# A change to a kernel

A Trainium2 kernel in raw Bass. Each change is traced through the code before it is run; then its result is given, and at the end why.

## The inputs

From the reference program:

~~~python
kernel_name = 'mk_flamingo_gated_d2_seqx_r8_1e4a97'
~~~

The reference program's inputs, by name, type and shape:

~~~text
x: float32 [16, 256, 128]
ctx_1024: float32 [16, 64, 128]
mask_BxS2_if1: int32 [16, 64]
mask_BxS2_ik0: int32 [16, 64]
g_xattn: float32 [2]
g_ffn: float32 [2]
L0_xattn_Wq: float32 [128, 128]
L0_xattn_Wk: float32 [128, 128]
L0_xattn_Wv: float32 [128, 128]
L0_xattn_Wo: float32 [128, 128]
L0_ffn_wqkv: float32 [2, 128, 1536]
L0_ffn_q_scale: float32 [2, 64]
L0_ffn_k_scale: float32 [2, 64]
L0_ffn_wo: float32 [2, 512, 128]
L0_ffn_ln_g: float32 [2, 128]
L0_ffn_ln_b: float32 [2, 128]
L0_ffn_w1: float32 [2, 128, 682]
L0_ffn_b1: float32 [2, 682]
L0_ffn_w2: float32 [2, 341, 128]
L0_ffn_b2: float32 [2, 128]
L1_xattn_Wq: float32 [128, 128]
L1_xattn_bq: float32 [128]
L1_xattn_Wk: float32 [128, 128]
L1_xattn_bk: float32 [128]
L1_xattn_Wv: float32 [128, 128]
L1_xattn_bv: float32 [128]
L1_xattn_Wfc: float32 [128, 128]
L1_xattn_bfc: float32 [128]
L1_ffn_router_w: float32 [8, 128]
L1_ffn_w1: float32 [128, 1536]
L1_ffn_w2: float32 [1536, 128]
~~~

## The kernel

This version passes the check below. Parts that the changes do not touch are left out, as marked.

~~~python
from contextlib import ExitStack
import numpy as np
import concourse.bass as bass
from concourse import mybir
F32 = mybir.dt.float32
F32R = mybir.dt.float32r
BF16 = mybir.dt.bfloat16
I32 = mybir.dt.int32
U32 = mybir.dt.uint32
ALU = mybir.AluOpType
ACT = mybir.ActivationFunctionType
AX_X = mybir.AxisListType.X
P = 128
D = 128
B, S, SC = 16, 256, 64
T = B * S // P
UPS = S // P
# ... lines 18 to 20 left out
LH, LD, WIN = 8, 64, 64
LP = LH // 2
INNER = LH * LD
# ... lines 24 to 29 left out
UNROLL = 4
# ... lines 31 to 33 left out
def position_tables():
    f = np.float32
    half = np.arange(0, LD, 2, dtype=f)
    inv = f(1.0) / np.power(f(10000.0), half / f(LD))
# ... lines 38 to 40 left out
    base = (half + f(0.4 * LD)) / f(1.4 * LD)
# ... lines 42 to 45 left out
    sgn = np.concatenate([-np.ones(LD // 2, f), np.ones(LD // 2, f)])
    c = np.stack([cos * sc * f(QK_SCALE), cos / sc], 1)
    s = np.stack([sin * sc * sgn * f(QK_SCALE), sin / sc * sgn], 1)
    lay = lambda a: a.reshape(UPS, P, 2, LD).transpose(1, 0, 2, 3).reshape(P, -1).astype(f)
    return lay(c), lay(s)
def constants():
# ... lines 52 to 62 left out
    iota = np.broadcast_to(np.arange(E, dtype=f), (P, E))
    c32 = np.concatenate([np.eye(P, dtype=f), own, half, iota, cos, sin, tri, causal], 1)
    x, q = p // WIN, p % WIN
    m = np.zeros((P, UPS, 2, WIN), f)
    k = np.arange(WIN)
    for u in range(UPS):
# ... lines 69 to 77 left out
def after(eng, sem, count):
    if count > 0:
        eng.wait_ge(sem, count)
# ... lines 81 to 83 left out
class Shared:
    def __init__(self, nc, a, out, ctx):
# ... lines 86 to 88 left out
        self.x, self.y, self.y2 = sb("x", T * D), sb("y", T * D), sb("y2", T * D)
# ... lines 90 to 93 left out
        o, nt = P, UPS * 2 * LD
# ... lines 95 to 100 left out
        self.cos_t, self.sin_t = c32[:, o:o + nt], c32[:, o + nt:o + 2 * nt]
        o += 2 * nt
        self.tri, self.causal = c32[:, o:o + P], c32[:, o + P:o + P + SC]
        self.ident16 = c16[:, 0:P]
        self.lmask = c16[:, P:].rearrange("p (u n) -> p u n", u=UPS)
# ... lines 106 to 119 left out
        self.wqkv, self.lwo = sb("wqkv", 3 * INNER), sb("lwo", LP * D)
        self.scl = sb("scl", 4 * LD)
# ... lines 122 to 129 left out
def tok(t, n):
    return t[:, D * n:D * n + D]
# ... lines 132 to 154 left out
def load_attention_weights(sp, g, l):
    a = g.a
    sp.dma_start(g.wqkv[:, :], a["L0_ffn_wqkv"][l]).then_inc(g.s_aw, 16)
    sp.dma_start(g.lwo[:, :].rearrange("p (c d) -> p c d", d=D), a["L0_ffn_wo"][l].rearrange("(c p) d -> p c d", p=P))\
        .then_inc(g.s_aw, 16)
    for i, name in enumerate(("L0_ffn_q_scale", "L0_ffn_k_scale")):
        v = a[name][l]
        sp.dma_start(g.scl[:, LD * i:LD * i + LD], v.partition_broadcast(P)).then_inc(g.s_aw, 16)
        lo = 2 * LD + LD * i
        sp.dma_start(g.scl[:, lo:lo + LD // 2], v[LD // 2:LD].partition_broadcast(P)).then_inc(g.s_aw, 16)
        sp.dma_start(g.scl[:, lo + LD // 2:lo + LD], v[0:LD // 2].partition_broadcast(P)).then_inc(g.s_aw, 16)
# ... lines 166 to 181 left out
class Norm:
# ... lines 183 to 190 left out
    def rstd(self, g, k, t):
        g.wait_ge(self.s_st, 2 * k + 2)
        after(g, self.s_nm, k - 1)
        g.tensor_scalar(t[:, 8:9], t[:, 7:8], 1e-5, None, ALU.add).then_inc(self.s_rs, 1)
        g.wait_ge(self.s_rs, 2 * k + 1)
        g.tensor_tensor(t[:, 9:10], t[:, 8:9], self.g.neg_half, ALU.pow).then_inc(self.s_rs, 1)
    def norm(self, v, k, t, dst, src):
        v.wait_ge(self.s_rs, 2 * k + 2)
        v.tensor_scalar(dst, src, t[:, 6:7], t[:, 9:10], ALU.subtract, ALU.mult).then_inc(self.s_nm, 1)
    def totals(self, k):
        return [(self.s_st, 2 * k), (self.s_rs, 2 * k), (self.s_nm, k)]
class Setup(Phase):
# ... lines 203 to 276 left out
    def small_parts(self, v, l):
        g = self.g
        for i in range(2):
            v.wait_ge(self.s_ks, 2 * l + i + 1)
            low, src = g.kT[l][HALF:P, B * SC * i:B * SC * i + B * SC], self.ps_k[i][HALF:P, :]
            if l:
                v.scalar_tensor_tensor(out=low, in0=src, scalar=g.bk[HALF:P, i:i + 1], in1=low, op0=ALU.add, op1=ALU.subtract)\
                    .then_inc(self.s_kl, 1)
            else:
                v.tensor_tensor(low, src, low, ALU.subtract).then_inc(self.s_kl, 1)
    def vector(self, v):
# ... lines 288 to 293 left out
        for n in range(B):
            v.wait_ge(self.s_vp, n + 1)
            v.tensor_tensor(tok(g.vall[0], n), self.ps_v[n % 4][:, 0:D], g.maskc[:, n:n + 1].broadcast_to([P, D]), ALU.mult)\
                .then_inc(self.s_ve, 1)
            v.tensor_tensor(tok(g.vall[1], n), self.ps_v[n % 4][:, D:2 * D], g.bv[:, :], ALU.add).then_inc(self.s_ve, 1)
            if n in (6, 12):
                self.small_parts(v, n // 12)
        for l in range(2):
            v.tensor_copy(self.maskf[l][:, :], self.maski[l][:, :]).then_inc(self.s_md, 1)
            v.wait_ge(self.s_md, 3 + 2 * l)
            v.tensor_scalar(g.padrow[l][HALF:HALF + 1, :], self.maskf[l][HALF:HALF + 1, :], 0.0, -1e10 * XD ** 0.5 if l else PADDED,
                            ALU.is_equal, ALU.mult).then_inc(self.s_md, 1)
# ... lines 306 to 310 left out
        v.tensor_tensor(kT, kT, self.maskf[1][:, :].unsqueeze(1).broadcast_to([P, 2, B * SC]), ALU.mult).then_inc(self.s_md, 1)
# ... lines 312 to 317 left out
class Cross(Phase):
    def __init__(self, g, first=None):
        super().__init__(g, "x")
        self.signals = first.signals if first else [g.sem(f"x_{i}") for i in (
            "z", "h", "hc", "q", "qc", "kb", "pr", "cr", "qr", "vb", "s", "e", "t", "tc", "o", "oc", "w", "up", "sm",
            "ot", "on", "nt", "nc")]
        self.s_z, self.s_h, self.s_hc, self.s_q, self.s_qc, self.s_kb, self.s_pr, self.s_cr, self.s_qr, self.s_vb, self.s_s, \
            self.s_e, self.s_t, self.s_tc, self.s_o, self.s_oc, self.s_w, self.s_up, self.s_sm, self.s_ot, self.s_on, \
            self.s_nt, self.s_nc = self.signals
        self.ln, self.ly = (first.ln, first.ly) if first else (Norm(g, "x_ln"), Norm(g, "x_ly"))
    def begin(self, l):
        self.room(l)
        self.st, self.st2, self.stat = self.many("st", 2, 16), self.many("st2", 2, 16), self.many("stat", 2, 2 * XH)
        self.h, self.hT = self.many("h", 2, D), self.many("hT", 2, D)
# ... lines 332 to 337 left out
        self.ps_s, self.ps_t = self.bank("ps_s", 2), self.bank("ps_t", 2)
        self.ps_x, self.ps_q, self.ps_o, self.ps_w = (self.bank(f"ps{i}") for i in range(4))
        self.close()
    def totals(self, l):
# ... lines 342 to 344 left out
        done += [(s, k) for s in (self.s_h, self.s_hc, self.s_q, self.s_qc, self.s_qr, self.s_s, self.s_e, self.s_t,
                                  self.s_tc, self.s_o, self.s_oc, self.s_w, self.s_up, self.s_ot, self.s_nt, self.s_nc)]
# ... lines 347 to 353 left out
    def tensor(self, pe, l):
        g, ps_s, ps_t, ps_o, ps_w = self.g, self.ps_s, self.ps_t, self.ps_o, self.ps_w
        for s in range(T + 9):
# ... lines 357 to 365 left out
            if 0 <= n < T:
                k = T * l + n
                pe.wait_ge(self.ln.s_nm, k + 1)
                after(pe, self.s_hc, k)
                pe.transpose(self.ps_x[:, 0:P], self.h[n % 2][:, :], g.ident).then_inc(self.s_h, 1)
            n = s - 3
            if 0 <= n < T:
                k = T * l + n
                pe.wait_ge(self.s_hc, k + 1)
                after(pe, self.s_qc, k)
                after(pe, self.s_qr, k)
                for i in range(2):
                    m = pe.matmul(self.ps_q[:, P * i:P * i + P], g.wq[l][:, P * i:P * i + P], self.hT[n % 2][:, :], start=True, stop=True)
                m.then_inc(self.s_q, 1)
            n = s - 7
            if 0 <= n < T:
                k = T * l + n
                pe.wait_ge(self.s_oc, k + 1)
# ... lines 384 to 387 left out
            if 0 <= n < T:
# ... lines 389 to 396 left out
                for i in range(2):
                    dst, at, half = ps_s[:, 512 * i:512 * i + 512], slice(512 * i, 512 * i + 512), slice(P * i, P * i + P)
                    pe.matmul(dst, self.qhh[n % 2][:, half], self.khl[b % 2][:, at], start=True, stop=False)
                    m = pe.matmul(dst, self.qlm[n % 2][0:rows, half], self.khm[b % 2][0:rows, at], start=False, stop=True)
                m.then_inc(self.s_s, 1)
# ... lines 402 to 408 left out
            if 0 <= n < T:
# ... lines 410 to 414 left out
                m.then_inc(self.s_t, 1)
            n = s - 6
            if 0 <= n < T:
# ... lines 418 to 421 left out
                for pair in range(XP):
                    r, j = divmod(pair, 4)
                    m = pe.matmul(ps_o[32 * j:32 * j + 32, P * r:P * r + P], self.vpair[b % 2][:, 32 * pair:32 * pair + 32],
                                  self.eT[n % 2][:, P * pair:P * pair + P], start=True, stop=True)
                m.then_inc(self.s_o, 1)
    def scalar(self, act, l):
        g, ps_o, ps_w = self.g, self.ps_o, self.ps_w
        for s in range(T + 9):
# ... lines 430 to 434 left out
            if 0 <= n < T:
# ... lines 436 to 438 left out
                act.activation(self.hT[n % 2][:, :], self.ps_x[:, 0:P], ACT.Copy).then_inc(self.s_hc, 1)
            n = s - 3
            if 0 <= n < T:
                k = T * l + n
                act.wait_ge(self.s_q, k + 1)
                after(act, self.s_s, k - 1)
                for i in range(2 if l else 1):
                    at = slice(P * i, P * i + P) if l else slice(0, 2 * P)
                    q = act.activation(self.qhh[n % 2][:, at], self.ps_q[:, at], ACT.Identity, bias=g.bq[:, i:i + 1] if l else 0.0)
                q.then_inc(self.s_qc, 1)
            n = s - 2
            if 0 <= n < T and n % 2 == 0:
                k, b = T * l + n, n // 2
                act.wait_ge(self.s_cr, 4 * (l + 1))
                after(act, self.s_s, k - 2)
                act.activation(self.khm[b % 2][HALF:HALF + 1, :].rearrange("p (h k) -> p h k", k=SC),
                               g.padrow[l][HALF:HALF + 1, SC * b:SC * b + SC].unsqueeze(1).broadcast_to([1, XH, SC]), ACT.Copy)\
                    .then_inc(self.s_pr, 1)
            n = s - 8
            if 0 <= n < T:
# ... lines 459 to 461 left out
                act.activation(self.onT[n % 2][:, :], ps_w[:, P:2 * P], ACT.Copy).then_inc(self.s_nc, 1)
            n = s - 5
            if 0 <= n < T:
                k = T * l + n
                act.wait_ge(self.s_t, k + 1)
                after(act, self.s_o, k - 1)
                act.activation(self.eT[n % 2][:, :], self.ps_t[:, :], ACT.Copy).then_inc(self.s_tc, 1)
            n = s - 6
            if 0 <= n < T:
                k = T * l + n
                act.wait_ge(self.s_o, k + 1)
                after(act, self.s_ot, k - 1)
                act.activation(self.od[n % 2][:, :], ps_o[:, 0:2 * P], ACT.Copy).then_inc(self.s_oc, 1)
    def vector(self, v, l):
        g, ps_s, ps_o, ps_w = self.g, self.ps_s, self.ps_o, self.ps_w
        for t in self.qlm:
            v.tensor_copy(t[HALF:P, :].rearrange("p (i t) -> p i t", i=2), g.tri[HALF:P, :].unsqueeze(1).broadcast_to([HALF, 2, P]))\
                .then_inc(self.s_cr, 1)
        for t in self.khm:
            v.tensor_copy(t[HALF:P, :].rearrange("p (h k) -> p h k", k=SC), g.causal[HALF:P, :].unsqueeze(1).broadcast_to([HALF, XH, SC]))\
                .then_inc(self.s_cr, 1)
        for s in range(T + (9 if l else 11)):
            n = s - 9
            if 0 <= n < T:
                v.wait_ge(self.s_w, T * l + n + 1)
                v.scalar_tensor_tensor(out=tok(g.x, n), in0=ps_w[:, 0:D], scalar=g.tg[:, l:l + 1], in1=tok(g.x, n),
                                       op0=ALU.mult, op1=ALU.add).then_inc(self.s_up, 1)
            n = s - 7
            if 0 <= n < T:
# ... lines 491 to 494 left out
                inv = self.stat[n % 2][:, XH:2 * XH].rearrange("p (r e) -> p r e", e=2)
                v.reciprocal(inv, o4[:, :, 16:18]).then_inc(self.s_on, 1)
                v.wait_ge(self.s_on, 2 * k + 1)
                v.tensor_tensor(self.on[n % 2][:, :].rearrange("p (r e d) -> p r e d", e=2, d=XD),
                                o4[:, :, 0:16].rearrange("p r (e d) -> p r e d", e=2),
                                inv.unsqueeze(3).broadcast_to([P, XP, 2, XD]), ALU.mult).then_inc(self.s_on, 1)
            n = s
            if 0 <= n < T:
                self.ln.stats(v, T * l + n, self.st[n % 2], tok(g.x, n))
            n = s - 1
            if 0 <= n < T:
                after(v, self.s_h, T * l + n - 1)
                self.ln.norm(v, T * l + n, self.st[n % 2], self.h[n % 2][:, :], tok(g.x, n))
            n = s - 3
            if 0 <= n < T:
                k = T * l + n
                v.wait_ge(self.s_qc, k + 1)
                after(v, self.s_s, k - 1)
                up = slice(0, HALF)
                if l:
                    for i in range(2):
                        at = slice(P * i, P * i + P)
                        q = v.scalar_tensor_tensor(out=self.qlm[n % 2][up, at], in0=self.ps_q[up, at], scalar=g.bq[up, i:i + 1],
                                                   in1=self.qhh[n % 2][up, at], op0=ALU.add, op1=ALU.subtract)
                else:
                    q = v.tensor_tensor(self.qlm[n % 2][up, :], self.ps_q[up, 0:2 * P], self.qhh[n % 2][up, :], ALU.subtract)
                q.then_inc(self.s_qr, 1)
            n = s - 11
            if not l and 0 <= n < T:
                self.ly.norm(v, n, self.st2[n % 2], tok(g.y, n), tok(g.x, n))
            n = s - 10
            if not l and 0 <= n < T:
                v.wait_ge(self.s_up, n + 1)
                self.ly.stats(v, n, self.st2[n % 2], tok(g.x, n))
            n = s - 4
            if 0 <= n < T:
                k = T * l + n
                v.wait_ge(self.s_s, k + 1)
                sc = ps_s[:, :].rearrange("p (h k) -> p h k", k=SC)
                v.tensor_reduce(self.stat[n % 2][:, 0:XH], sc, AX_X, ALU.max, negate=True).then_inc(self.s_sm, 1)
                v.wait_ge(self.s_sm, 2 * k + 1)
                after(v, self.s_t, k - 1)
                v.tensor_tensor(self.e[n % 2][:, :].rearrange("p (h k) -> p h k", k=SC), sc,
                                self.stat[n % 2][:, 0:XH].unsqueeze(2).broadcast_to([P, XH, SC]), ALU.add).then_inc(self.s_sm, 1)
    def gpsimd(self, p, l):
# ... lines 540 to 544 left out
        if l:
            for t in self.vpair:
                p.tensor_copy(t[:, :].rearrange("p (r c) -> p r c", c=32)[:, :, 16:18],
                              g.halves.unsqueeze(1).broadcast_to([P, XP, 2])).then_inc(self.s_z, 1)
            p.wait_ge(self.s_z, 6)
        for s in range(T + (4 if l else 10)):
# ... lines 551 to 554 left out
            if 0 <= n < T:
                self.ln.rstd(p, T * l + n, self.st[n % 2])
            n = s - 2
            if 0 <= n < T and n % 2 == 0:
                k, b = T * l + n, n // 2
                after(p, self.s_s, k - 2)
                for blk, rows in ((self.khl, P), (self.khm, HALF)):
                    src = g.kT[l][0:rows, :].rearrange("p (i n) -> p i n", i=2)[:, :, SC * b:SC * b + SC]
                    for i in range(2):
                        m = p.tensor_tensor(blk[b % 2][0:rows, 512 * i:512 * i + 512].rearrange("p (h k) -> p h k", k=SC),
                                            src[:, i, :].unsqueeze(1).broadcast_to([rows, XH // 2, SC]),
                                            g.own[0:rows, :].unsqueeze(2).broadcast_to([rows, XH // 2, SC]), ALU.mult)
# ... lines 567 to 569 left out
            if 0 <= n < T and n % 2 == 0:
                k, b = T * l + n, n // 2
                base = 3 * (T // 2) + 2 * b if l else 3 * b
                after(p, self.s_o, k - 2)
# ... lines 574 to 581 left out
                if not l:
                    p.tensor_tensor(self.vpair[b % 2][:, :].rearrange("p (r c) -> p r c", c=32)[:, :, 16:18],
                                    g.halves.unsqueeze(1).broadcast_to([P, XP, 2]),
                                    g.maskc[:, b:b + 1].unsqueeze(2).broadcast_to([P, XP, 2]), ALU.mult).then_inc(self.s_vb, 1)
def load_shifted(sp, h, s_d, src, n, k):
    r = n % UNROLL
# ... lines 588 to 591 left out
def landed(k):
    return (48 if k % 2 else 32) * (k // UNROLL + 1)
class Local(Phase):
    def __init__(self, g, first=None):
        super().__init__(g, "a")
        self.signals = first.signals if first else [g.sem(f"a_{i}") for i in (
            "tab", "z", "h", "hc", "vc", "t", "kc", "s", "en", "et", "o", "oc", "y", "yc", "qk", "v", "sq", "r", "ss", "n",
            "hr", "wh", "wr", "nq", "qc", "mx", "e", "ec")]
        self.s_tab, self.s_z, self.s_h, self.s_hc, self.s_vc, self.s_t, self.s_kc, self.s_s, self.s_en, self.s_et, self.s_o, \
            self.s_oc, self.s_y, self.s_yc, self.s_qk, self.s_v, self.s_sq, self.s_r, self.s_ss, self.s_n, self.s_hr, \
            self.s_wh, self.s_wr, self.s_nq, self.s_qc, self.s_mx, self.s_e, self.s_ec = self.signals
        self.s_d = first.s_d if first else [g.sem(f"a_d{i}") for i in range(UNROLL)]
        self.s_vx = first.s_vx if first else [g.sem(f"a_vx{i}") for i in range(4)]
    def begin(self, l):
        self.room(l)
        nt = UPS * 2 * LD
        self.rtab = self.sb("rtab", 2 * nt)
        self.h = self.many("h", UNROLL, D)
        self.hT, self.hTr = self.many("hT", UNROLL, D, F32R), self.many("hTr", UNROLL, D, F32R)
        self.wqh, self.wqr = self.sb("wqh", 3 * INNER, F32R), self.sb("wqr", 3 * INNER, F32R)
        self.sq = self.sb("sq", 2 * INNER)
        self.rot, self.rot2 = self.many("rot", 2, 2 * INNER), self.sb("rot2", 2 * INNER)
        self.stat = self.many("stat", 4, 64)
        self.qT = self.many("qT", 2, LP * P)
        self.kTr = self.many("kTr", 2, LP * S)
        self.vt, self.vx = self.many("vt", UNROLL, INNER), self.many("vx", 2, INNER)
        self.e, self.eT = self.many("e", 2, LP * 2 * P), self.many("eT", 2, LP * 2 * P)
        self.oT = self.many("oT", 2, INNER)
        self.ps_qk, self.ps_s, self.ps_t = self.bank("ps_qk", 2), self.bank("ps_s", 2), self.bank("ps_t", 2)
        self.ps_a, self.ps_b = self.bank("ps_a"), self.bank("ps_b")
        self.close()
    def totals(self, l):
        k = T * (l + 1)
        done = [(self.s_tab, 4 * (l + 1)), (self.s_z, 2 * (l + 1)), (self.s_wh, l + 1), (self.s_wr, l + 1), (self.s_qk, 2 * k),
                (self.s_sq, 2 * k), (self.s_r, 4 * k), (self.s_n, 4 * k), (self.s_qc, k), (self.s_mx, 5 * k), (self.s_s, 2 * k),
                (self.s_e, 8 * k), *((x, 4 * k) for x in self.s_vx)]
        done += [(s, landed(k - UNROLL + r)) for r, s in enumerate(self.s_d)]
        return done + [(s, k) for s in (self.s_h, self.s_hc, self.s_vc, self.s_t, self.s_kc, self.s_en, self.s_et,
                                        self.s_o, self.s_oc, self.s_y, self.s_yc, self.s_v, self.s_ss, self.s_hr, self.s_nq,
                                        self.s_ec)]
    def sync(self, sp, l):
        sp.wait_ge(self.s_z, 2 * l + 2)
        for s in range(T + 5):
            n = s
            if 0 <= n < T:
                k = T * l + n
                after(sp, self.s_h, k - UNROLL + 1)
                load_shifted(sp, self.h, self.s_d, self.g.y, n, k)
            n = s - 5
            if 0 <= n < T:
                k, half = T * l + n, slice(0, WIN) if n % 2 else slice(WIN, P)
                sp.wait_ge(self.s_vc, k + 1)
                after(sp, self.s_o, k - 3 if n % 2 else k - 2)
                sp.dma_start(self.vx[n // 2 % 2][half, :], self.vt[n % UNROLL][half, :]).then_inc(self.s_vx[n % 4], 16)
    def project_h(self, pe, dst, n, lo):
        h, hr = self.hT[n % UNROLL], self.hTr[n % UNROLL]
        pe.matmul(dst, h[:, :], self.wqh[:, lo:lo + 512], start=True, stop=False)
        pe.matmul(dst, h[:, :], self.wqr[:, lo:lo + 512], start=False, stop=False)
        return pe.matmul(dst, hr[:, :], self.wqh[:, lo:lo + 512], start=False, stop=True)
    def scores(self, pe, pair, e, x, u, b):
        rows, at = slice(LD * e, LD * e + LD), P * (LP * e + pair)
        ky = self.kTr[b % 2][rows, S * pair:S * pair + S].rearrange("p (w k) -> p w k", k=WIN)
        own, other = local_keys(2 * u + x)
        if other is None:
            ky = ky[:, own:own + 1, :].broadcast_to([LD, 2, WIN])
        elif other < own:
            ky = ky[:, other:own + 1, :][:, ::-1, :]
        else:
            ky = ky[:, own:other + 1, :]
        dst = self.ps_s[WIN * x:WIN * x + WIN, at:at + P].rearrange("p (w k) -> p w k", k=WIN)
        return pe.matmul(dst, self.qT[u][rows, P * pair + WIN * x:P * pair + WIN * x + WIN], ky, start=False, stop=(pair == LP - 1))
    def tensor(self, pe, l):
        g, ps_s, ps_t, ps_a, ps_b = self.g, self.ps_s, self.ps_t, self.ps_a, self.ps_b
        pe.wait_ge(self.s_wh, l + 1)
        pe.wait_ge(self.s_wr, l + 1)
        for s in range(T + 8):
            n = s - 5
            if 0 <= n < T:
                k, u, b = T * l + n, n % 2, n // 2
                pe.wait_ge(self.s_qc, k + 1)
                pe.wait_ge(self.s_kc, k + 1)
                for e in range(2):
                    after(pe, self.s_e, 8 * (k - 1) + 4 * e + 4)
                    pe.matmul(ps_s[:, 512 * e:512 * e + 512], g.ident16, g.lmask[:, u, :].unsqueeze(1).broadcast_to([P, LP, P]),
                              start=True, stop=False)
                    for pair in range(LP):
                        for x in range(2):
                            m = self.scores(pe, pair, e, x, u, b)
                    m.then_inc(self.s_s, 1)
            n = s - 1
            if 0 <= n < T:
                k = T * l + n
                pe.wait_ge(self.s_d[n % UNROLL], landed(k))
                after(pe, self.s_hc, k)
                after(pe, self.s_hr, k)
                after(pe, self.s_yc, k - 7)
                pe.transpose(ps_a[:, 0:P], self.h[n % UNROLL][:, :], g.ident).then_inc(self.s_h, 1)
            n = s - 6
            if 0 <= n < T:
                k = T * l + n
                pe.wait_ge(self.s_en, k + 1)
                pe.wait_ge(self.s_qc, min(k + 2, T * l + T))
                pe.wait_ge(self.s_kc, min(k + 2, T * l + T))
# ... lines 695 to 700 stand in the diff
                pe.wait_ge(self.s_ec, k + 1)
                if u:
                    pe.wait_ge(self.s_vx[n % 4 - 1], 16 * (k // 4 + 1))
                    pe.wait_ge(self.s_vx[n % 4], 16 * (k // 4 + 1))
                after(pe, self.s_oc, k)
                pe.wait_ge(self.s_vc, min(k + 3, T * l + T))
                for pair in range(LP):
                    for x in range(2):
                        vv = self.vx[b % 2] if 2 * u + x == 2 else self.vt[n % UNROLL]
                        for e in range(2):
                            at = P * (LP * e + pair) + WIN * x
                            m = pe.matmul(ps_b[LD * e:LD * e + LD, P * pair + WIN * x:P * pair + WIN * x + WIN],
                                          vv[:, P * pair + LD * e:P * pair + LD * e + LD],
                                          self.eT[u][:, at:at + WIN], start=True, stop=True)
                m.then_inc(self.s_o, 1)
            n = s - 4
            if 0 <= n < T:
                k = T * l + n
                pe.wait_ge(self.s_nq, k + 1)
                after(pe, self.s_ec, k - 1)
                for i in range(2 * LP):
                    if i == LP:
                        pe.wait_ge(self.s_n, 4 * k + 4)
                    m = pe.transpose(ps_t[:, P * i:P * i + P], self.rot[n % 2][:, P * i:P * i + P], g.ident)
                m.then_inc(self.s_t, 1)
            n = s - 2
            if 0 <= n < T:
# ... lines 728 to 748 stand in the diff
                after(pe, self.s_vc, k)
                after(pe, self.s_oc, k - 2)
                self.project_h(pe, ps_b[:, :], n, 1024).then_inc(self.s_v, 1)
    def scalar(self, act, l):
        g, ps_t, ps_b = self.g, self.ps_t, self.ps_b
        act.wait_ge(g.s_aw, g.n_aw * (l + 1))
        act.activation(self.wqh[:, :], g.wqkv[:, :], ACT.Copy).then_inc(self.s_wh, 1)
        for s in range(T + 7):
            n = s - 1
            if 0 <= n < T:
                k = T * l + n
                act.wait_ge(self.s_h, k + 1)
                after(act, self.s_v, k - UNROLL + 1)
                act.activation(self.hT[n % UNROLL][:, :], self.ps_a[:, 0:P], ACT.Copy).then_inc(self.s_hc, 1)
            n = s - 6
            if 0 <= n < T:
                k = T * l + n
                act.wait_ge(self.s_et, k + 1)
                after(act, self.s_o, k - 1)
                act.activation(self.eT[n % 2][:, :], ps_t[:, :], ACT.Copy).then_inc(self.s_ec, 1)
            n = s - 5
            if 0 <= n < T:
                k, stat = T * l + n, self.stat[n % 4]
                after(act, self.s_et, k - 1)
                for e in range(2):
                    act.wait_ge(self.s_mx, 5 * k + 2 * e + 2)
                    for pair in range(LP):
                        i, h = LP * e + pair, 48 + 2 * pair + e
# ... lines 777 to 788 stand in the diff
                act.wait_ge(self.s_t, k + 1)
                after(act, self.s_s, 2 * (k - 1))
                act.activation(self.kTr[b % 2][:, :].rearrange("p (r t) -> p r t", t=S)[:, :, P * u:P * u + P],
                               ps_t[:, 512:1024].rearrange("p (r t) -> p r t", t=P), ACT.Copy).then_inc(self.s_kc, 1)
# ... lines 793 to 798 stand in the diff
            if 0 <= n < T:
                k, u, b = T * l + n, n % 2, n // 2
                act.wait_ge(self.s_v, k + 1)
# ... lines 802 to 807 stand in the diff
        v.wait_ge(g.s_aw, g.n_aw * (l + 1))
        for u in range(UPS):
            for i, src in enumerate((g.cos_t, g.sin_t)):
                w = 2 * LD
                v.tensor_tensor(self.rtab[:, nt * i + w * u:nt * i + w * u + w], src[:, w * u:w * u + w],
                                g.scl[:, w * i:w * i + w], ALU.mult).then_inc(self.s_tab, 1)
        v.wait_ge(self.s_tab, 4 * (l + 1))
        v.wait_ge(self.s_z, 2 * (l + 1))
# ... lines 816 to 833 stand in the diff
                after(v, self.s_n, 4 * (k - 3))
# ... lines 835 to 856 stand in the diff
                k = T * l + n
                v.wait_ge(self.s_t, k + 1)
                after(v, self.s_s, 2 * (k - 1))
                v.tensor_copy(self.qT[n % 2][:, :], ps_t[:, 0:512]).then_inc(self.s_qc, 1)
            n = s - 5
            if 0 <= n < T:
# ... lines 863 to 889 stand in the diff
            p.memset(t[0:1, 64:D], 0.0).then_inc(self.s_z, 1)
        for s in range(T + 5):
# ... lines 892 to 908 stand in the diff
                p.wait_ge(self.s_mx, 5 * k + 5)
# ... lines 910 to 915 stand in the diff
        self.signals = first.signals if first else [g.sem(f"f_{i}") for i in (
            "z", "t", "hc", "g", "a", "y", "yc", "gl", "ac", "up")]
        self.s_z, self.s_t, self.s_hc, self.s_g, self.s_a, self.s_y, self.s_yc, self.s_gl, self.s_ac, self.s_up = self.signals
        self.s_d = first.s_d if first else [g.sem(f"f_d{i}") for i in range(UNROLL)]
        self.ln = first.ln if first else Norm(g, "f_ln")
    def begin(self, l):
        self.room(l)
        self.h, self.hn, self.hT = self.many("h", UNROLL, D), self.many("hn", 2, D), self.many("hT", 2, D)
        self.st = self.many("st", 2, 16)
        self.gl, self.act, self.yo = self.many("gl", 2, 3 * P), self.many("act", 2, 3 * P), self.many("yo", 2, D)
        self.ps_x, self.ps_y = [self.bank(f"ps_x{i}") for i in range(2)], [self.bank(f"ps_y{i}") for i in range(2)]
        self.ps_a, self.ps_g = [self.bank(f"ps_a{i}") for i in range(2)], [self.bank(f"ps_g{i}") for i in range(2)]
        self.close()
    def totals(self, l):
        k = T * (l + 1)
        done = [(self.s_z, 4 * (l + 1)), (self.s_gl, 3 * k), (self.s_ac, 3 * k)] + ([(self.s_up, T)] if l else [])
        done += [(s, landed(k - UNROLL + r)) for r, s in enumerate(self.s_d)]
        done += [(s, k) for s in (self.s_t, self.s_hc, self.s_g, self.s_a, self.s_y, self.s_yc)]
        return done + self.ln.totals(k)
    def sync(self, sp, l):
        sp.wait_ge(self.s_z, 4 * l + 2)
        for n in range(T):
            k = T * l + n
            after(sp, self.ln.s_nm, k - UNROLL + 1)
            load_shifted(sp, self.h, self.s_d, self.g.y2, n, k)
    def tensor(self, pe, l):
        g = self.g
        pe.wait_ge(g.s_mw, g.n_mw * (l + 1))
        for s in range(T + 7):
            n = s - 4
            if 0 <= n < T:
                k, u = T * l + n, n % 2
                pe.wait_ge(self.ln.s_nm, k + 1)
                after(pe, self.s_hc, k - 1)
                pe.transpose(self.ps_x[u][:, 0:P], self.hn[u][:, :], g.ident).then_inc(self.s_t, 1)
            n = s - 7
            if 0 <= n < T:
                k, u = T * l + n, n % 2
                pe.wait_ge(self.s_ac, 3 * k + 3)
                after(pe, self.s_yc, k - 1)
                for c, w in enumerate(HCH):
                    w += c == 2
                    m = pe.matmul(self.ps_y[u][:, 0:D], self.act[u][0:w, P * c:P * c + P], g.mw2[0:w, D * c:D * c + D],
                                  start=(c == 0), stop=(c == 2))
                m.then_inc(self.s_y, 1)
            n = s - 5
            if 0 <= n < T:
                k, u = T * l + n, n % 2
                pe.wait_ge(self.s_hc, k + 1)
                after(pe, self.s_gl, 3 * (k - 1))
                for c, w in enumerate(HCH):
                    m = pe.matmul(self.ps_g[u][0:w, P * c:P * c + P], g.mw1[:, HID + P * c:HID + P * c + w], self.hT[u][:, :],
                                  start=True, stop=True)
                m.then_inc(self.s_g, 1)
                after(pe, self.s_ac, 3 * (k - 1))
                for c, w in enumerate(HCH):
                    m = pe.matmul(self.ps_a[u][0:w, P * c:P * c + P], g.mw1[:, P * c:P * c + w], self.hT[u][:, :],
                                  start=True, stop=True)
                m.then_inc(self.s_a, 1)
    def scalar(self, act, l):
        g = self.g
        act.wait_ge(g.s_mw, g.n_mw * (l + 1))
        for s in range(T + 5):
            n = s - 4
            if 0 <= n < T:
                k, u = T * l + n, n % 2
                act.wait_ge(self.s_t, k + 1)
                after(act, self.s_g, k - 1)
                after(act, self.s_a, k - 1)
                act.activation(self.hT[u][:, :], self.ps_x[u][:, 0:P], ACT.Identity, bias=g.vec[:, 1:2], scale=g.vec[:, 0:1])\
                    .then_inc(self.s_hc, 1)
# ... lines 987 to 994 left out
    def vector(self, v, l):
# ... lines 996 to 998 left out
        for s in range(T + 9):
            n = s - 6
            if 0 <= n < T:
# ... lines 1002 to 1004 left out
                after(v, self.s_y, k - 1)
                for c, w in enumerate(HCH):
                    at = slice(P * c, P * c + P)
                    v.scalar_tensor_tensor(out=self.act[u][0:w, at], in0=self.ps_a[u][0:w, at], scalar=g.vec[0:w, 2 + c:3 + c],
                                           in1=self.gl[u][0:w, at], op0=ALU.add, op1=ALU.mult).then_inc(self.s_ac, 1)
            n = s - 3
            if 0 <= n < T:
                after(v, self.s_t, T * l + n - 1)
                self.ln.norm(v, T * l + n, self.st[n % 2], self.hn[n % 2][:, :], self.h[n % UNROLL][:, :])
            n = s - 9
            if l and 0 <= n < T:
                v.wait_ge(self.s_yc, T + n + 1)
                v.scalar_tensor_tensor(out=tok(g.x, n), in0=self.yo[n % 2][:, :], scalar=g.tg[:, 2:3], in1=tok(g.x, n),
                                       op0=ALU.mult, op1=ALU.add).then_inc(self.s_up, 1)
            n = s - 8
            if 0 <= n < T:
                v.wait_ge(self.s_y, T * l + n + 1)
                if l:
                    after(v, self.s_up, n - 1)
                dst = self.yo[n % 2][:, :] if l else tok(g.y, n)
                v.tensor_tensor(dst, self.ps_y[n % 2][:, 0:D], tok(g.y2, n), ALU.add).then_inc(self.s_yc, 1)
            n = s - 2
            if 0 <= n < T:
                k = T * l + n
                v.wait_ge(self.s_d[n % UNROLL], landed(k))
                self.ln.stats(v, k, self.st[n % 2], self.h[n % UNROLL][:, :])
    def gpsimd(self, p, l):
        for t in self.h[::UPS]:
# ... lines 1033 to 1035 left out
        for n in range(T):
            self.ln.rstd(p, T * l + n, self.st[n % 2])
class Experts(Phase):
    def __init__(self, g):
        super().__init__(g, "m")
        self.s_t, self.s_hc, self.s_r, self.s_p, self.s_y, self.s_up, self.s_h, self.s_re, self.s_sq, self.s_top, self.s_comb, \
            self.s_yw, self.s_out = (g.sem(f"m_{i}") for i in (
                "t", "hc", "r", "p", "y", "up", "h", "re", "sq", "top", "comb", "yw", "out"))
        self.ln = Norm(g, "m_ln")
        self.room()
        self.h, self.hT, self.st = self.many("h", 2, D), self.many("hT", 2, D), self.many("st", 2, 16)
# ... lines 1047 to 1051 left out
    def sync(self, sp):
        g = self.g
        for n in range(T):
            sp.wait_ge(self.s_up, n + 1)
            sp.dma_start(g.out.rearrange("b s d -> (b s) d")[P * n:P * n + P, :], tok(g.x, n)).then_inc(self.s_out, 16)
        sp.wait_ge(self.s_out, 16 * T)
    def tensor(self, pe):
        g = self.g
        pe.wait_ge(g.s_ew, 48)
        for s in range(T + 4):
            n = s - 2
            if 0 <= n < T:
                pe.wait_ge(self.ln.s_nm, n + 1)
                after(pe, self.s_hc, n)
                pe.transpose(self.ps_x[:, 0:P], self.h[n % 2][:, :], g.ident).then_inc(self.s_t, 1)
            n = s - 3
            if 0 <= n < T:
                pe.wait_ge(self.s_hc, n + 1)
                after(pe, self.s_p, n)
                pe.matmul(self.ps_r[:, 0:E], self.hT[n % 2][:, :], g.rw[:, :], start=True, stop=True).then_inc(self.s_r, 1)
                for b in range(CH // 4):
                    after(pe, self.s_re, 3 * (n - 1) + b + 1)
                    for i in range(4):
                        c = 4 * b + i
                        m = pe.matmul(self.ps_h[b][:, P * i:P * i + P], g.w1[:, P * c:P * c + P], self.hT[n % 2][:, :],
# ... lines 1077 to 1079 left out
            if 0 <= n < T:
                pe.wait_ge(self.s_sq, 3 * n + 3)
# ... lines 1082 to 1088 left out
                m.then_inc(self.s_y, 1)
    def scalar(self, act):
        for s in range(T + 3):
            n = s - 2
            if 0 <= n < T:
                act.wait_ge(self.s_t, n + 1)
                after(act, self.s_r, n - 1)
                after(act, self.s_h, 3 * (n - 1))
                act.activation(self.hT[n % 2][:, :], self.ps_x[:, 0:P], ACT.Copy).then_inc(self.s_hc, 1)
            n = s - 3
            if 0 <= n < T:
                up = self.up[n % 2]
                act.wait_ge(self.s_r, n + 1)
                after(act, self.s_top, 6 * (n - 1))
                act.activation(self.rt[n % 2][:, 0:E], self.ps_r[:, 0:E], ACT.Sigmoid).then_inc(self.s_p, 1)
                after(act, self.s_y, n - 1)
# ... lines 1105 to 1107 left out
                for b in range(CH // 4):
                    act.wait_ge(self.s_re, 3 * n + b + 1)
                    r = up[:, 512 * b:512 * b + 512]
                    act.activation(r, r, ACT.Square).then_inc(self.s_sq, 1)
    def vector(self, v):
        g = self.g
        for s in range(T + 5):
# ... lines 1115 to 1117 left out
            if later:
                v.wait_ge(self.s_comb, 4 * n + 4)
                v.wait_ge(self.s_y, n + 1)
                v.tensor_tensor(self.yw[n % 2][:, :].rearrange("p (e d) -> p e d", d=D),
                                self.ps_y[:, :].rearrange("p (e d) -> p e d", d=D),
                                rt[:, 40:48].unsqueeze(2).broadcast_to([P, E, D]), ALU.mult).then_inc(self.s_yw, 1)
# ... lines 1124 to 1127 left out
            if s < T:
                self.ln.stats(v, s, self.st[s % 2], tok(g.x, s))
# ... lines 1130 to 1132 left out
            if later:
                v.wait_ge(self.s_yw, 2 * n + 1)
                v.reduce_sum(self.ys[n % 2][:, :], self.yw[n % 2][:, :].rearrange("p (e d) -> p d e", d=D), axis=AX_X)\
# ... lines 1136 to 1139 left out
            if 0 <= s - 1 < T:
                m = s - 1
                after(v, self.s_t, m - 1)
                self.ln.norm(v, m, self.st[m % 2], self.h[m % 2][:, :], tok(g.x, m))
            if top:
                v.wait_ge(self.s_top, 6 * i + 3)
                v.tensor_tensor(t[:, 18:19], t[:, 8:9], t[:, 9:10], ALU.add).then_inc(self.s_top, 1)
            if later:
                v.wait_ge(self.s_yw, 2 * n + 2)
                v.scalar_tensor_tensor(out=tok(g.x, n), in0=self.ys[n % 2][:, :], scalar=g.tg[:, 3:4], in1=tok(g.x, n),
                                       op0=ALU.mult, op1=ALU.add).then_inc(self.s_up, 1)
            if top:
                v.wait_ge(self.s_top, 6 * i + 4)
                v.tensor_scalar(t[:, 18:19], t[:, 18:19], 1e-20, None, ALU.add).then_inc(self.s_top, 1)
                v.wait_ge(self.s_top, 6 * i + 5)
                v.reciprocal(t[:, 19:20], t[:, 18:19]).then_inc(self.s_top, 1)
    def gpsimd(self, p):
        g = self.g
        for s in range(T + 4):
            if s < T:
                self.ln.rstd(p, s, self.st[s % 2])
            n = s - 4
            if 0 <= n < T:
                t = self.rt[n % 2]
                p.wait_ge(self.s_top, 6 * n + 6)
                p.tensor_scalar(t[:, 20:22], t[:, 8:10], t[:, 19:20], None, ALU.mult).then_inc(self.s_comb, 1)
                p.wait_ge(self.s_comb, 4 * n + 1)
                p.tensor_scalar(t[:, 24:32], g.iota, t[:, 16:17], t[:, 20:21], ALU.is_equal, ALU.mult).then_inc(self.s_comb, 1)
                p.wait_ge(self.s_comb, 4 * n + 2)
                p.tensor_scalar(t[:, 32:40], g.iota, t[:, 17:18], t[:, 21:22], ALU.is_equal, ALU.mult).then_inc(self.s_comb, 1)
                p.wait_ge(self.s_comb, 4 * n + 3)
                p.tensor_tensor(t[:, 40:48], t[:, 24:32], t[:, 32:40], ALU.add).then_inc(self.s_comb, 1)
# ... lines 1172 to 1297 left out
~~~

## The check

Each version is built for the chip and then run in the instruction-level simulator with its race detector on. The run must end, and the outputs must be finite and agree with the reference within bounds. A version can fail by a data race, a semaphore race, a deadlock, NaN or inf, wrong values, a read of memory that it has not written, or a refusal by the build. The simulator fills memory that was never written with NaN and refuses most reads of bytes that still belong to an earlier tile. The race detector takes semaphore waits and drains, with what follows from them, as order. Queue order serves between TensorE's matmuls and transposes, except in the row-tile case below; on another engine it does not order a compute instruction's write after an earlier compute instruction's read, whatever the distance. It also counts as data races, when nothing orders them, two engines on one PSUM bank and 32-partition quadrant, reads included; two matmuls from different row tiles of one tiling mode into one bank and quadrant; and two Pool instructions in which different Q7 cores both read or both write the same 16 partitions, the cores being counted from each operand's start partition. A wait on an engine's compute instruction covers its earlier compute instructions. Most reads of SBUF or PSUM bytes last written under another tensor's name are refused, padding included.

## Change 1, to the kernel above

~~~diff
--- before.py
+++ after.py
@@ -695,6 +695,17 @@
                 for i in range(2 * LP):
                     m = pe.transpose(ps_t[:, P * i:P * i + P], self.e[n % 2][:, P * i:P * i + P], g.ident)
                 m.then_inc(self.s_et, 1)
+            n = s - 8
+            if 0 <= n < T:
+                k = T * l + n
+                pe.wait_ge(self.s_oc, k + 1)
+                after(pe, self.s_yc, k)
+                pe.wait_ge(self.s_hc, min(k + 8, T * l + T))
+                pe.wait_ge(self.s_hr, min(k + 8, T * l + T))
+                for pair in range(LP):
+                    m = pe.matmul(ps_a[:, 0:D], self.oT[n % 2][:, P * pair:P * pair + P], g.lwo[:, D * pair:D * pair + D],
+                                  start=(pair == 0), stop=(pair == LP - 1))
+                m.then_inc(self.s_y, 1)
             n = s - 7
             if 0 <= n < T:
                 k, u, b = T * l + n, n % 2, n // 2
@@ -728,21 +739,10 @@
                 k = T * l + n
                 pe.wait_ge(self.s_hc, k + 1)
                 pe.wait_ge(self.s_hr, k + 1)
-                after(pe, self.s_r, 4 * k)
-                after(pe, self.s_sq, 2 * k)
                 for i in range(2):
+                    after(pe, self.s_sq, 2 * (k - 1) + i + 1)
+                    after(pe, self.s_r, 4 * (k - 1) + 2 * i + 2)
                     self.project_h(pe, self.ps_qk[:, 512 * i:512 * i + 512], n, 512 * i).then_inc(self.s_qk, 1)
-            n = s - 8
-            if 0 <= n < T:
-                k = T * l + n
-                pe.wait_ge(self.s_oc, k + 1)
-                after(pe, self.s_yc, k)
-                pe.wait_ge(self.s_hc, min(k + 8, T * l + T))
-                pe.wait_ge(self.s_hr, min(k + 8, T * l + T))
-                for pair in range(LP):
-                    m = pe.matmul(ps_a[:, 0:D], self.oT[n % 2][:, P * pair:P * pair + P], g.lwo[:, D * pair:D * pair + D],
-                                  start=(pair == 0), stop=(pair == LP - 1))
-                m.then_inc(self.s_y, 1)
             n = s - 4
             if 0 <= n < T:
                 k = T * l + n
@@ -777,12 +777,12 @@
                         act.activation(self.e[n % 2][:, P * i:P * i + P], self.ps_s[:, P * i:P * i + P], ACT.Exp,
                                        bias=stat[:, 24 + i:25 + i], scale=stat[:, h:h + 1], accum_out=stat[:, 8 + i:9 + i])\
                             .then_inc(self.s_e, 1)
-            n = s - 2
-            if 0 <= n < T:
-                k = T * l + n
-                after(act, self.s_ss, k)
-                act.wait_ge(self.s_qk, 2 * k + 1)
-                act.activation(self.sq[:, 0:INNER], self.ps_qk[:, 0:INNER], ACT.Square).then_inc(self.s_sq, 1)
+            n = s - 7
+            if 0 <= n < T:
+                k = T * l + n
+                act.wait_ge(self.s_o, k + 1)
+                after(act, self.s_y, k - 1)
+                act.activation(self.oT[n % 2][:, :], ps_b[:, :], ACT.Copy).then_inc(self.s_oc, 1)
             n = s - 4
             if 0 <= n < T:
                 k, u, b = T * l + n, n % 2, n // 2
@@ -793,6 +793,12 @@
             n = s - 2
             if 0 <= n < T:
                 k = T * l + n
+                after(act, self.s_ss, k)
+                act.wait_ge(self.s_qk, 2 * k + 1)
+                act.activation(self.sq[:, 0:INNER], self.ps_qk[:, 0:INNER], ACT.Square).then_inc(self.s_sq, 1)
+            n = s - 2
+            if 0 <= n < T:
+                k = T * l + n
                 act.wait_ge(self.s_qk, 2 * k + 2)
                 act.activation(self.sq[:, INNER:], self.ps_qk[:, INNER:], ACT.Square).then_inc(self.s_sq, 1)
             n = s - 4
@@ -802,6 +808,34 @@
                 after(act, self.s_o, k - 3)
                 after(act, self.s_vx[n % 4], 16 * (k // 4))
                 act.activation(self.vt[n % UNROLL][:, :], ps_b[:, :], ACT.Copy).then_inc(self.s_vc, 1)
+    def maxima(self, v, l, n, e):
+        if 0 <= n < T:
+            k, st = T * l + n, self.stat[n % 4]
+            v.wait_ge(self.s_s, 2 * k + e + 1)
+            v.tensor_reduce(st[:, 4 * e:4 * e + 4], self.ps_s[:, 512 * e:512 * e + 512].rearrange("p (r k) -> p r k", k=P), AX_X,
+                            ALU.max, negate=True).then_inc(self.s_mx, 1)
+            v.wait_ge(self.s_mx, 5 * k + 2 * e + 1)
+            v.wait_ge(self.s_n, 4 * k + 2)
+            v.tensor_tensor(st[:, 24 + 4 * e:28 + 4 * e], st[:, 4 * e:4 * e + 4],
+                            st[:, 48:56].rearrange("p (r e) -> p e r", e=2)[:, e, :], ALU.mult).then_inc(self.s_mx, 1)
+    def rotate(self, v, l, n, i):
+        if 0 <= n < T:
+            k, u, nt = T * l + n, n % 2, UPS * 2 * LD
+            if i:
+                after(v, self.s_n, 4 * (k - 1) + 3)
+            else:
+                after(v, self.s_nq, k)
+            after(v, self.s_t, k - 1)
+            v.wait_ge(self.s_sq, 2 * k + i + 1)
+            at = slice(INNER * i, INNER * i + INNER)
+            qk, out1, out2 = (t[:, at].rearrange("p (h d) -> p h d", d=LD) for t in (self.ps_qk, self.rot[u], self.rot2))
+            lo = 2 * LD * u + LD * i
+            cos_, sin_ = self.rtab[:, lo:lo + LD], self.rtab[:, nt + lo:nt + lo + LD]
+            v.tensor_tensor(out1, qk, cos_.unsqueeze(1).broadcast_to([P, LH, LD]), ALU.mult).then_inc(self.s_r, 1)
+            swapped = qk.rearrange("p h (o d) -> p h o d", o=2)[:, :, ::-1, :]
+            v.tensor_tensor(out2.rearrange("p h (o d) -> p h o d", o=2), swapped,
+                            sin_.rearrange("p (o d) -> p o d", o=2).unsqueeze(1).broadcast_to([P, LH, 2, LD // 2]), ALU.mult)\
+                .then_inc(self.s_r, 1)
     def vector(self, v, l):
         g, ps_s, ps_t, ps_qk = self.g, self.ps_s, self.ps_t, self.ps_qk
         nt = UPS * 2 * LD
@@ -816,18 +850,8 @@
         v.wait_ge(self.s_wh, l + 1)
         v.tensor_tensor(self.wqr[:, :], g.wqkv[:, :], self.wqh[:, :], ALU.subtract).then_inc(self.s_wr, 1)
         for s in range(T + 8):
-            n = s - 5
-            if 0 <= n < T:
-                k, st = T * l + n, self.stat[n % 4]
-                for e in range(2):
-                    v.wait_ge(self.s_s, 2 * k + e + 1)
-                    v.tensor_reduce(st[:, 4 * e:4 * e + 4], ps_s[:, 512 * e:512 * e + 512].rearrange("p (r k) -> p r k", k=P), AX_X,
-                                    ALU.max, negate=True).then_inc(self.s_mx, 1)
-                    v.wait_ge(self.s_mx, 5 * k + 2 * e + 1)
-                    if e == 0:
-                        v.wait_ge(self.s_n, 4 * k + 3)
-                    v.tensor_tensor(st[:, 24 + 4 * e:28 + 4 * e], st[:, 4 * e:4 * e + 4],
-                                    st[:, 48:56].rearrange("p (r e) -> p e r", e=2)[:, e, :], ALU.mult).then_inc(self.s_mx, 1)
+            self.rotate(v, l, s - 3, 0)
+            self.maxima(v, l, s - 5, 0)
             n = s - 3
             if 0 <= n < T:
                 k = T * l + n
@@ -835,22 +859,22 @@
                 v.wait_ge(self.s_sq, 2 * k + 2)
                 v.reduce_sum(self.stat[n % 4][:, 32:48], self.sq[:, :].rearrange("p (h d) -> p h d", d=LD), axis=AX_X)\
                     .then_inc(self.s_ss, 1)
+            self.maxima(v, l, s - 5, 1)
+            self.rotate(v, l, s - 3, 1)
+            n = s - 8
+            if 0 <= n < T:
+                v.wait_ge(self.s_y, T * l + n + 1)
+                v.tensor_tensor(tok(g.y2, n), self.ps_a[:, 0:D], tok(g.y, n), ALU.add).then_inc(self.s_yc, 1)
             n = s - 1
             if 0 <= n < T:
                 k, r = T * l + n, n % UNROLL
                 v.wait_ge(self.s_hc, k + 1)
                 after(v, self.s_v, k - UNROLL + 1)
                 v.tensor_tensor(self.hTr[r][:, :], self.ps_a[:, 0:P], self.hT[r][:, :], ALU.subtract).then_inc(self.s_hr, 1)
-            n = s - 7
-            if 0 <= n < T:
-                k = T * l + n
-                v.wait_ge(self.s_o, k + 1)
-                after(v, self.s_y, k - 1)
-                v.tensor_copy(self.oT[n % 2][:, :], self.ps_b[:, :]).then_inc(self.s_oc, 1)
             n = s - 3
             if 0 <= n < T:
                 k, r = T * l + n, self.rot[n % 2][:, 0:INNER]
-                v.wait_ge(self.s_r, 4 * k + 4)
+                v.wait_ge(self.s_r, 4 * k + 2)
                 v.tensor_tensor(r, r, self.rot2[:, 0:INNER], ALU.add).then_inc(self.s_nq, 1)
             n = s - 4
             if 0 <= n < T:
@@ -863,27 +887,6 @@
                 k, stat = T * l + n, self.stat[n % 4]
                 v.wait_ge(self.s_e, 8 * k + 8)
                 v.reciprocal(stat[:, 16:24], stat[:, 8:16]).then_inc(self.s_mx, 1)
-            n = s - 2
-            if 0 <= n < T:
-                k, u = T * l + n, n % 2
-                after(v, self.s_n, 4 * (k - 1) + 1)
-                after(v, self.s_nq, k)
-                after(v, self.s_t, k - 1)
-                for i in range(2):
-                    v.wait_ge(self.s_sq, 2 * k + i + 1)
-                    at = slice(INNER * i, INNER * i + INNER)
-                    qk, out1, out2 = (t[:, at].rearrange("p (h d) -> p h d", d=LD) for t in (ps_qk, self.rot[u], self.rot2))
-                    lo = 2 * LD * u + LD * i
-                    cos_, sin_ = self.rtab[:, lo:lo + LD], self.rtab[:, nt + lo:nt + lo + LD]
-                    v.tensor_tensor(out1, qk, cos_.unsqueeze(1).broadcast_to([P, LH, LD]), ALU.mult).then_inc(self.s_r, 1)
-                    swapped = qk.rearrange("p h (o d) -> p h o d", o=2)[:, :, ::-1, :]
-                    v.tensor_tensor(out2.rearrange("p h (o d) -> p h o d", o=2), swapped,
-                                    sin_.rearrange("p (o d) -> p o d", o=2).unsqueeze(1).broadcast_to([P, LH, 2, LD // 2]),
-                                    ALU.mult).then_inc(self.s_r, 1)
-            n = s - 8
-            if 0 <= n < T:
-                v.wait_ge(self.s_y, T * l + n + 1)
-                v.tensor_tensor(tok(g.y2, n), self.ps_a[:, 0:D], tok(g.y, n), ALU.add).then_inc(self.s_yc, 1)
     def gpsimd(self, p, l):
         g = self.g
         for t in self.h[::UPS]:
@@ -892,17 +895,11 @@
             n = s - 3
             if 0 <= n < T:
                 k, t = T * l + n, self.stat[n % 4]
-                r = self.rot[n % 2][:, INNER:]
-                p.wait_ge(self.s_r, 4 * k + 4)
-                p.tensor_tensor(r, r, self.rot2[:, INNER:], ALU.add).then_inc(self.s_n, 1)
                 p.wait_ge(self.s_ss, k + 1)
                 after(p, self.s_e, 8 * (k - 3))
                 p.tensor_scalar(t[:, 32:48], t[:, 32:48], 1e-24, None, ALU.max).then_inc(self.s_n, 1)
-                p.wait_ge(self.s_n, 4 * k + 2)
+                p.wait_ge(self.s_n, 4 * k + 1)
                 p.tensor_tensor(t[:, 48:64], t[:, 32:48], g.neg_half.broadcast_to([P, 16]), ALU.pow).then_inc(self.s_n, 1)
-                p.wait_ge(self.s_n, 4 * k + 3)
-                r = r.rearrange("p (h d) -> p h d", d=LD)
-                p.tensor_tensor(r, r, t[:, 56:64].unsqueeze(2).broadcast_to([P, LH, LD]), ALU.mult).then_inc(self.s_n, 1)
             n = s - 5
             if 0 <= n < T:
                 k = T * l + n
@@ -910,6 +907,15 @@
                 e3 = self.e[n % 2][:, :].rearrange("p (r k) -> p r k", k=P)
                 p.tensor_tensor(e3, e3, self.stat[n % 4][:, 16:24].unsqueeze(2).broadcast_to([P, 8, P]), ALU.mult)\
                     .then_inc(self.s_en, 1)
+            n = s - 3
+            if 0 <= n < T:
+                k, t = T * l + n, self.stat[n % 4]
+                r = self.rot[n % 2][:, INNER:]
+                p.wait_ge(self.s_r, 4 * k + 4)
+                p.tensor_tensor(r, r, self.rot2[:, INNER:], ALU.add).then_inc(self.s_n, 1)
+                p.wait_ge(self.s_n, 4 * k + 3)
+                r = r.rearrange("p (h d) -> p h d", d=LD)
+                p.tensor_tensor(r, r, t[:, 56:64].unsqueeze(2).broadcast_to([P, LH, LD]), ALU.mult).then_inc(self.s_n, 1)
 class Mlp(Phase):
     def __init__(self, g, first=None):
         super().__init__(g, "f")
~~~

### Trace

1. Hunks in order.
 - PE: the y block (n=s-8, `ps_a`, `oT`, `s_y`) moves ahead of the s-7 block.
 - PE: the projection (n=s-2) waits per half on `s_sq` and `s_r` before writing `ps_qk`.
 - ACT: `sq` first half moves after an s-7 block that now copies `ps_b` to `oT` (`s_oc`) and the s-4 kT copy; second `sq` half and `vt` copy follow.
 - DVE: new helpers `maxima` (`ps_s`, `stat`, `s_mx`) and `rotate` (`ps_qk`, `rot`, `rot2`, `s_r`), with rotate moved from s-2 to s-3.
 - DVE order: rotate0, maxima0, reduce_sum, maxima1, rotate1, y2 (s-8), hTr (s-1), q add (s-3), qT copy (s-4), reciprocal.
 - Pool: `s_n` order becomes max, pow, k add, k mult, with en (s-5) placed between.

2. PE `ps_a`. The transpose for n=s-1 has `after(pe, self.s_yc, k - 7)`. In trip s it is tile s-1, needing yc of tile s-8, count s-7 for l=0. With k=s-1, k-7=s-8, which covers tile s-9. The y matmul of tile s-8 follows in the same trip, after the transpose, and needs yc ≥ s-8. The transpose overwrites tile s-9's y, already read. It also waits `s_hc`, `s_hr` ≥ k, so tile s-2's transposed h is consumed. The y matmul waits hc and hr ≥ min(s, T), meaning tile s-1 copied and subtracted. The order is sound at both ends; at s=T+7 the wait is T.

3. Can PE wait in y for something later in DVE's trip? PE trip s: scores(s-5), transpose(s-1), et(s-6), y(s-8) needing hr of tile s-1 and oc of tile s-8. DVE trip s: rotate0(s-3), maxima0(s-5), sum, maxima1, rotate1, then y2(s-8) with `v.wait_ge(self.s_y, T * l + n + 1)`, then hTr(s-1). PE's y(s-8) waits `self.s_hr, min(k + 8, T * l + T)`, k=T*l+s-8, so it needs s_hr ≥ T*l+s: the increment for tile s-1. DVE issues hTr(s-1) only after y2(s-8) in the same trip. y2(s-8) needs y(s-8). That is a candidate cycle.

4. First occurrence, l=0, s=8, n=0. PE: `pe.wait_ge(self.s_hr, min(0 + 8, T))`, T=16*256/128=32, so 8. s_hr is incremented once per tile in DVE's n=s-1 block; tile 7 gives the 8th, at trip s=8. Before that, in trip 8, the added lines are
 `n = s - 8` / `v.wait_ge(self.s_y, T * l + n + 1)`, that is s_y ≥ 1. s_y gets its first increment from the y matmul of tile 0, behind the wait for s_hr ≥ 8. After trips 1..7 s_hr is 7. Is the printed order really y2 before s-1? In the hunk at new line 859, after `self.rotate(v, l, s - 3, 1)` come `n = s - 8` and the y2 tensor_tensor, then the context line `n = s - 1` with `self.hTr`. Yes. Before the change y2 was last in the trip, after hTr.

5. Does any other increment of s_hr or s_y exist? `s_hr` appears in `hTr` subtract only, among the printed lines; `totals` lists (s_hr, k), one per tile, so 32 per layer and no spare increments. `s_y` is likewise k in `totals`, with one PE increment. So neither wait can be met otherwise. For tile 7, the ACT side gives s_hc 8 freely: transpose(7) is ahead of y(0) in PE trip 8. Only s_hr is blocked. The cycle is PE y(0) → s_hr 8 → DVE behind s_y 1 → PE y(0).

6. Could the engines fail earlier than s=8? Projection waits: tile k, half i: `after(pe, self.s_sq, 2 * (k - 1) + i + 1)`, with k=1: 1 then 2; `s_r`: 2 then 4. These are rotate's increments for tile 0, halves 0 and 1, at DVE trip 3. PE is at trip 3 in project(1), after scores(-2), transpose(2). Transpose(2) needs `s_hr` ≥ 2, tiles 0 and 1 at DVE trips 1, 2. Rotate(0,0) at DVE trip 3 needs sq ≥ 1 from ACT trip 2. Fine. Rotate1 needs `after(v, self.s_n, 4 * (k - 1) + 3)`, zero-gated for k=0 (value -1).

7. Rotate at trip 4, tile 1: half 0 needs `s_nq` ≥ 1 (DVE trip 3), sq ≥ 3. ACT's `sq` first half for tile 1 is in its trip 3, with `after(act, self.s_ss, 1)`, satisfied by DVE trip 3's reduce_sum. That reduce sits between rotate0(0) and rotate1(0) and needs sq ≥ 2. ACT's trip 2 gives both halves for qk(0). Closes. Half 1 of tile 1 needs s_n ≥ 3: Pool's k add of tile 0, fourth count being the mult; the third increment is the add, which reads `rot2[:, INNER:]`. Right count. Pool in trip 3 waits s_r ≥ 4, given by DVE trip 3.

8. `maxima` first runs at s=5, tile 0: s_s ≥ 1 and s_n ≥ 2, where the second increment is pow, as intended. s_s needs PE scores(0), needing qc and kc ≥ 1. qT copy of tile 0 is DVE trip 4, needing s_t ≥ 1; PE transposes(0) at trip 4 need `s_nq` ≥ 1 and s_n ≥ 4. Pool trip 3 delivers 4. kc comes from ACT trip 4. No block. Maxima0 of tile 0 at DVE trip 5 precedes hTr(4), but PE scores(0) is first in PE trip 5 and needs nothing of tile 4. Good.

9. Trip 6, PE: et(0) waits `s_en` ≥ 1, `s_qc` ≥ 2, `s_kc` ≥ 2. en(0) is Pool trip 5 after reciprocal(0), at DVE trip 5, whose `s_mx` count is 5 per tile; matches 4 maxima increments plus one. qc 2 arrives in DVE trip 5, kc 2 in ACT trip 5. Pool trip 5's en(0) stands before the add of tile 2; the PE transposes(1) of trip 5 need s_n ≥ 8, from Pool trip 4. Good. ACT trip 6 eT(0) waits s_et, fine.

10. Trip 7, PE o(0): `s_ec` ≥ 1, `s_vc` ≥ 3: vt of tile 2 at ACT trip 6. `after(pe, self.s_oc, k)` gives zero. ACT trip 7 then copies `oT[0]` from `ps_b` after s_o ≥ 1, making s_oc 1. ACT's s-7 block precedes the vt copy of tile 3 on the same engine. PE order in trip 7 is o(0) then `project_h` to `ps_b` for tile 5's s-2 block; that v projection (tile 5) waits `s_oc` ≥ k-2=3? The block containing that wait is after the n=s-4 block; its n line is omitted, and the vt copy uses the s-4 index. With n=s-4=3 the wait is oc ≥ 1, tile 0's. That agrees with `vc` ≥ 3. No block before trip 8.

11. Trip 8 itself: PE passes scores(3), transpose(7) (hr ≥ 7, given by DVE trip 7; yc ≥ 0 skipped), et(2), then stops at s_hr ≥ 8. DVE trip 8: rotate(5), maxima(3), sum(5) can all proceed from earlier PE work (qk(5) issued in PE trip 7, scores(3) issued), then stops at s_y ≥ 1. Both stay stopped. Pool and ACT run out of inputs.

12. Races en route: `ps_qk` half reads and `ps_b`/`oT` on ACT are gated by s_sq, s_r, s_o, s_y. `ps_qk` halves occupy separate banks (`bank("ps_qk", 2)`, 512 fp32 each), so ACT squaring half 1 beside DVE rotating half 0 touches different banks; rotate waits sq ≥ 2k+i+1, covering its own half. No earlier failure is visible.

13. Ranking: the hr/y cycle at tile 0 is certain on every schedule, since it rests on single-source counts. Nothing in trips 0 to 7 fails first. The forecast is a deadlock in the first Local layer, with PE waiting for s_hr 8 and DVE for s_y 1.

Verdict before the run: it deadlocks (chance of passing: 3 in 100).

### Result

The version deadlocked.

~~~text
DeadlockException: Deadlock detected!
simulate(): machine quiescent with 26 timeline(s) still parked — deadlock:
  Core 0: PE waits for DVE, DVE waits for PE.
  Core 0: PE is stuck at I-2856 (Matmult, kernel.py:706): a_hr (Sem164) is 7 and must be >= 8. DVE I-18271 (TensorTensor, kernel.py:873) would add 1, but comes 2 instructions after I-18268, where DVE is stuck; 56 more instructions would add to it.
  Core 0: DVE is stuck at I-18
~~~

## Trying a fix

Steps 3 and 4 of the trace found this cycle: PE's I-2856 waits for a_hr 8, still 7, and DVE's I-18271 that would add it comes after I-18268, where DVE is stuck. The rest of DVE's line is cut; it is likely the y2 addition.

~~~diff
--- before.py
+++ after.py
@@ -862,8 +862,4 @@
             self.maxima(v, l, s - 5, 1)
             self.rotate(v, l, s - 3, 1)
-            n = s - 8
-            if 0 <= n < T:
-                v.wait_ge(self.s_y, T * l + n + 1)
-                v.tensor_tensor(tok(g.y2, n), self.ps_a[:, 0:D], tok(g.y, n), ALU.add).then_inc(self.s_yc, 1)
             n = s - 1
             if 0 <= n < T:
@@ -872,4 +868,8 @@
                 after(v, self.s_v, k - UNROLL + 1)
                 v.tensor_tensor(self.hTr[r][:, :], self.ps_a[:, 0:P], self.hT[r][:, :], ALU.subtract).then_inc(self.s_hr, 1)
+            n = s - 8
+            if 0 <= n < T:
+                v.wait_ge(self.s_y, T * l + n + 1)
+                v.tensor_tensor(tok(g.y2, n), self.ps_a[:, 0:D], tok(g.y, n), ALU.add).then_inc(self.s_yc, 1)
             n = s - 3
             if 0 <= n < T:
~~~

DVE now gives s_hr for tile s-1 before it waits for y of tile s-8, so PE's guard on ps_a stays whole. The y matmul needs nothing that DVE issues after y2 in that trip. The next transpose still waits for s_yc of tile s-8. No count or buffer changes. What remains is a race or wait that the early stop hid; the split s_n, s_r and s_oc counts agree on paper. Chance of passing: 88 in 100.

The patched version passed the check.

The run confirms the cure through both Local layers, in the simulator alone, since the patched version was not run on a chip. The patch adds no wait: it only moves the y2 add behind the `hTr` subtract. It gives up only the change's place for y2 ahead of that subtract; y2 still stands before the q add, and every other hunk stays. No hunk was tested alone. The tries' statements hold.

## Why change 1 failed

The deciding rule is in the code: a wait blocks every later instruction on its engine, the one that would release the other side included. Before the change the y2 add came last in the trip, after the subtract, so PE's guard on `ps_a` was always met. A chip would hang too; the Trainium skill's page "Debugging Trainium Hangs" names unsatisfiable semaphore waits as a cause (chip not run).

The trace in hindsight. The trace's forecast of a deadlock was right. Step 4 decided it, with steps 3 and 5 giving the order and the single source of each increment.

Step 2 is false in "needing yc of tile s-8, count s-7": k-7 with k=s-1 is s-8, covering tiles up to s-9, as its next sentence recounts. Step 10 is false in "`project_h` to `ps_b` for tile 5's s-2 block", put right there to tile 3, and in "its n line is omitted": the diff prints `n = s - 4` and `k = T * l + n` as context just before that block's waits. Its value oc ≥ 1 is right.

The first result settles that trips 0 to 7 let PE reach the y matmul. The patched version's pass bears out step 12 for that version: no race that the deadlock had hidden showed in the later trips.

To carry over. When a block with a wait is moved earlier inside an engine's loop trip, list the increments that it now stands ahead of, and check, from the first trip where both blocks run, whether the instruction that would meet the wait needs one of them, be it directly, through what it depends on, or through a wait before it on its own engine.
